# A change to a kernel

A Trainium2 kernel in Tile. Each change is traced through the code before it is run; then its result is given, and at the end why.

## The inputs

The reference program's inputs, by name, type and shape:

~~~text
x: float32 [3125, 64]
src: int32 [100000]
dst: int32 [100000]
edge_attr_128: float32 [100000, 128]
edge_attr_64: float32 [100000, 64]
edge_type_32: int32 [100000]
L0_gnn_relation_weight: float32 [32, 64, 64]
L0_gnn_res_w1: float32 [64, 64]
L0_gnn_res_w2: float32 [64, 64]
L2_gnn_W_f: float32 [256, 64]
L2_gnn_b_f: float32 [64]
L2_gnn_W_s: float32 [256, 64]
L2_gnn_b_s: float32 [64]
L3_gnn_W1l: float32 [64, 320]
L3_gnn_b1l: float32 [320]
L3_gnn_W1r: float32 [64, 320]
L3_gnn_b1r: float32 [320]
L3_gnn_att1: float32 [5, 64]
L3_gnn_bias1: float32 [64]
L3_gnn_W2l: float32 [64, 320]
L3_gnn_b2l: float32 [320]
L3_gnn_W2r: float32 [64, 320]
L3_gnn_b2r: float32 [320]
L3_gnn_att2: float32 [5, 64]
L3_gnn_bias2: float32 [64]
L3_gnn_Wfc: float32 [64, 64]
L3_gnn_bfc: float32 [64]
~~~

## The kernel

This version passes the check below. Parts that the changes do not touch are left out, as marked.

~~~python
from contextlib import ExitStack
from types import SimpleNamespace
import numpy as np
import concourse.bass as bass
import concourse.tile as tile
from concourse import mybir
from concourse.bass import ds
from concourse._compat import with_exitstack
F32 = mybir.dt.float32
I32 = mybir.dt.int32
I16 = mybir.dt.int16
U8 = mybir.dt.uint8
BF = mybir.dt.bfloat16
AF = mybir.ActivationFunctionType
OP = mybir.AluOpType
AX = mybir.AxisListType
ET = mybir.EngineType
PSUM = bass.MemoryType.PSUM
DRAM = bass.MemoryType.DRAM
P = 128
D = 64
R = 32
H = 5
T = 4
EC = T * P
UNROLL = 8
LN_EPS = 1e-5
NEG = -1e30
# ... lines 29 to 35 stand in the diff
MASK = 2.0 ** 100
@with_exitstack
def any_order(ctx: ExitStack, tc: tile.TileContext, a: dict, out: bass.AP):
    nc = tc.nc
    N = out.shape[0]
    NP = a["x"].shape[0]
    NB = NP // P
    NC = a["src"].shape[1]
    NBD = NB + 1
    WJ = -(-(NB * NC + UNROLL) // P)
    NW = WJ * P
    const = ctx.enter_context(tc.tile_pool(name="const", bufs=1))
    dram = ctx.enter_context(tc.tile_pool(name="dram", bufs=1, space=DRAM))
    iota_i = const.tile([P, P], I32)
    nc.gpsimd.iota(iota_i, pattern=[[1, P]], base=0, channel_multiplier=0)
    iota = const.tile([P, P], F32)
    nc.vector.tensor_copy(iota, iota_i)
    pcol_i = const.tile([P, 1], I32)
    nc.gpsimd.iota(pcol_i, pattern=[[0, 1]], base=0, channel_multiplier=1)
    pcol = const.tile([P, 1], F32)
    nc.vector.tensor_copy(pcol, pcol_i)
    ident = const.tile([P, P], F32)
    nc.vector.tensor_scalar(ident, iota, pcol, None, op0=OP.is_equal)
    neg_col = const.tile([P, 1], F32)
    nc.vector.memset(neg_col, NEG)
    bcol = const.tile([P, NBD], F32)
    nc.vector.tensor_scalar(bcol, iota[:, :NBD], float(P), None, op0=OP.mult)
    nc.vector.memset(bcol[:, NB:], -float(P))
    src = const.tile([P, NC, T], I32)
    nc.sync.dma_start(src, a["src"])
    dst = const.tile([P, NC, T], F32)
    wl = const.tile([1, 2, NW], I32)
    total = const.tile([1, 1], I32)
    deg = const.tile([P, NB], F32)
    x = const.tile([P, NB, D], F32)
    nc.sync.dma_start(x, a["x"].rearrange("(b p) d -> p b d", p=P))
    att_pool = ExitStack()
    att_ix = att_pool.enter_context(tc.tile_pool(name="att_ix", bufs=1))
    six = att_ix.tile([P, NC, T], I32)
    dix = att_ix.tile([P, NC, T], I32)
    table0 = dram.tile([R * NP, 2 * D], F32)
    with tc.tile_pool(name="prep", bufs=1) as prep, tc.tile_pool(name="prep_ps", bufs=1, space=PSUM) as pps:
# ... lines 78 to 83 left out
        nc.vector.tensor_scalar(typ_f, typ, float(NP), None, op0=OP.mult)
        nc.vector.tensor_tensor(six, typ_f, src, op=OP.add)
        nc.vector.tensor_tensor(typ_f, typ_f, dst, op=OP.add)
        nc.vector.tensor_scalar(dix, typ_f, 2.0, None, op0=OP.mult)
        HC = NC // 2
        rows_i = prep.tile([HC, 2, EC], I32)
        nc.scalar.dma_start(rows_i, a["dst_rows"].rearrange("(h p) k -> p h k", p=HC))
        rows = prep.tile([HC, 2, EC], F32)
        nc.vector.tensor_copy(rows, rows_i)
        ends = prep.tile([HC, 2, 2], F32)
        nc.vector.tensor_reduce(ends[:, 0, :], rows, AX.X, OP.min)
        nc.vector.tensor_reduce(ends[:, 1, :], rows, AX.X, OP.max)
        eps_ = pps.tile([P, 2, NC], F32)
        for s in range(2):
            for h in range(2):
                nc.tensor.transpose(eps_[:, s, h * HC:(h + 1) * HC], ends[:, s, h:h + 1].to_broadcast([HC, P]),
                                    ident[:HC, :HC])
# ... lines 101 to 103 left out
        nc.vector.tensor_scalar(lo, pcol, float(P), None, op0=OP.mult)
        hi = prep.tile([P, 1], F32)
        nc.vector.tensor_scalar(hi, lo, float(P), None, op0=OP.add)
# ... lines 107 to 141 left out
        step = prep.tile([P, NB], F32)
# ... lines 143 to 150 left out
        wt = prep.tile([P, WJ], F32)
# ... lines 152 to 165 left out
    def item_regs(i, u):
        def load(row, engines, top):
            return nc.values_load(wl[0:1, row, ds(i + u, 1)], engines=engines, min_val=0, max_val=top,
                                  skip_runtime_bounds_check_because="the list is clamped")
# ... lines 170 to 172 left out
    def gather(pool, ix, c, tables, width, tag):
        it = pool.tile([P, T], I32, tag=tag + "_ix")
        nc.gpsimd.tensor_copy(it, ix[:, ds(c, 1), :].rearrange("p o t -> p (o t)"))
        g = pool.tile([P, T, width], F32, tag=tag)
        for t in range(T):
            nc.gpsimd.indirect_dma_start(
                out=g[:, t, :], out_offset=None, in_=tables,
                in_offset=bass.IndirectOffsetOnAxis(ap=it[:, t:t + 1], axis=0))
        return g
# ... lines 182 to 185 left out
        m = work.tile([P, T, P], F32, tag="ends")
# ... lines 187 to 189 left out
    def ends_t_of(work, psum, m, mask):
# ... lines 191 to 197 left out
        neg = work.tile([P, T, P], F32, tag="neg")
        nc.scalar.activation(neg, pt, AF.Identity, bias=neg_col, scale=-NEG)
        return mt, neg
    def new_max(work, psum, logits, h, neg, old, new):
# ... lines 202 to 204 left out
        junk = work.tile([P, T, P], F32, tag="junk", bufs=2)
# ... lines 206 to 230 left out
    def transposed(pool, psum, v):
        vt = pool.tile([D + 1, NP], F32, tag="vt")
        nc.vector.memset(vt[D:D + 1, :], 1.0)
        for b0 in range(0, NB, 4):
            n = min(4, NB - b0)
            pv = psum.tile([D, 4, P], F32, tag="pv", bufs=2)
# ... lines 237 to 240 left out
    with tc.tile_pool(name="t0", bufs=1) as t0, tc.tile_pool(name="t0w", bufs=3) as t0w, \
            tc.tile_pool(name="t0p", bufs=4, space=PSUM) as t0p:
        xt = t0.tile([D, NP], F32)
# ... lines 244 to 247 left out
        for b in range(NB):
            st = t0w.tile([P, R, 2 * D], F32)
# ... lines 250 to 259 left out
    with tc.tile_pool(name="a0", bufs=1) as a0:
# ... lines 261 to 265 left out
        with tc.tile_pool(name="w0", bufs=3) as work, tc.tile_pool(name="p0", bufs=1, space=PSUM) as psum:
            def attention(c, b):
                gs = gather(work, six, c, table0, 2 * D, "gs")
                gd = gather(work, dix, c, halves, D, "gd")
                ef = work.tile([P, T, D], F32)
                nc.sync.dma_start(ef, a["ef64"][ds(c, 1)].rearrange("o p t d -> (o p) t d"))
                m = ends_of(work, c, b)
                mt, neg = ends_t_of(work, psum, m, True)
# ... lines 274 to 276 left out
                att = work.tile([P, T, 1], F32)
# ... lines 278 to 291 left out
                po = psum.tile([P, D + 2], F32)
# ... lines 293 to 299 left out
        with tc.tile_pool(name="n0", bufs=1) as work, tc.tile_pool(name="n0w", bufs=3) as roll, \
                tc.tile_pool(name="np0", bufs=2, space=PSUM) as psum:
# ... lines 302 to 328 left out
    with tc.tile_pool(name="a1", bufs=1) as a1:
# ... lines 330 to 340 left out
        with tc.tile_pool(name="w1", bufs=4) as work, tc.tile_pool(name="p1", bufs=4, space=PSUM) as psum:
            for step_ in range(4):
# ... lines 343 to 345 left out
                def propagate(c, b):
                    g = gather(work, src, c, table1, D, "g")
                    m = ends_of(work, c, b)
                    po = psum.tile([P, D], F32)
# ... lines 350 to 357 left out
        with tc.tile_pool(name="n1", bufs=1) as work:
            nc.vector.tensor_tensor(x, x, y, op=OP.add)
            layernorm(work, x, x)
    with tc.tile_pool(name="a2", bufs=1) as a2:
# ... lines 362 to 372 left out
        with tc.tile_pool(name="n2", bufs=1) as work, tc.tile_pool(name="np2", bufs=2, space=PSUM) as psum:
# ... lines 374 to 382 left out
        with tc.tile_pool(name="w2", bufs=3) as work, tc.tile_pool(name="p2", bufs=2, space=PSUM) as psum:
            def convolve(c, b):
# ... lines 385 to 408 left out
                po = psum.tile([P, D], F32)
# ... lines 410 to 414 left out
        with tc.tile_pool(name="n2b", bufs=1) as work:
# ... lines 416 to 419 left out
    HD = H * D
    K = D + 1
    with tc.tile_pool(name="a3", bufs=1) as a3:
# ... lines 423 to 429 left out
        for layer in (1, 2):
# ... lines 431 to 436 left out
            bias = a3.tile([P, D], F32)
# ... lines 438 to 445 left out
            with tc.tile_pool(name="n3", bufs=1) as work, tc.tile_pool(name="n3w", bufs=3) as roll, \
                    tc.tile_pool(name="np3", bufs=2, space=PSUM) as psum:
                vt = transposed(work, psum, x if layer == 1 else hid)
                for b in range(NB):
# ... lines 450 to 453 left out
                    xl = roll.tile([P, HD], F32)
# ... lines 455 to 463 left out
            with tc.tile_pool(name="w3", bufs=2) as work, tc.tile_pool(name="p3", bufs=1, space=PSUM) as psum:
                def attend(c, b):
                    g = gather(work, src, c, table3, HD, "g")
                    m = ends_of(work, c, b)
                    mt, neg = ends_t_of(work, psum, m, True)
# ... lines 469 to 489 left out
                    po = psum.tile([P, H, K], F32)
# ... lines 491 to 498 left out
            with tc.tile_pool(name="n3b", bufs=1) as work:
# ... lines 500 to 512 left out
        with tc.tile_pool(name="n4", bufs=1) as work, tc.tile_pool(name="np4", bufs=2, space=PSUM) as psum:
# ... lines 514 to 528 left out
class Background:
    def __init__(self, lanes=1, rest=0):
        self.tasks, self.lanes, self.rest = [], lanes, rest
    def add(self, *tasks):
        self.tasks += [[task, 0] for task in tasks]
    def add_next(self, *tasks):
        self.tasks[self.lanes:self.lanes] = [[task, 0] for task in tasks]
    def step(self, n=1):
        for _ in range(n):
            for entry in self.tasks[:self.lanes]:
                if entry[1]:
                    entry[1] -= 1
                    continue
                got = next(entry[0], self)
                if got is self:
                    self.tasks.remove(entry)
                elif got:
                    entry[1] = self.rest
# ... lines 547 to 549 left out
    def step(self, n=1):
        for _ in range(n):
            for stream in self.streams:
                stream.step()
# ... lines 554 to 556 left out
def split(nc, hi, mid, lo, v, r1):
    for _ in split_steps(nc, hi, mid, lo, v, r1):
        pass
# ... lines 560 to 562 left out
    nc.vector.tensor_tensor(r1, v, hi, op=OP.subtract)
# ... lines 564 to 566 left out
    nc.vector.tensor_tensor(lo, r1, mid, op=OP.subtract)
    yield 1
def rsqrt_steps(nc, y, v, t, n_steps=4):
    nc.vector.tensor_scalar(t.bitcast(I32), v.bitcast(I32), 1, None, op0=OP.arith_shift_right)
# ... lines 571 to 588 left out
def in_order(ctx: ExitStack, tc: tile.TileContext, a: dict, out: bass.AP, s0, stop=None):
    nc = tc.nc
    N = out.shape[0]
    NP = a["x"].shape[0]
    NB = NP // P
    NC = a["src"].shape[1]
    NG = NC // G
    E = s0.E
    x, src, rel, pcols, ident, ident_b, high = s0.x, s0.src, s0.rel, s0.pcols, s0.ident, s0.ident_b, s0.high
    const = ctx.enter_context(tc.tile_pool(name="const", bufs=1))
    dram = ctx.enter_context(tc.tile_pool(name="dram", bufs=1, space=DRAM))
    RUNS = some_blocks(NB)
    ones3 = const.tile([P, P], BF)
    nc.vector.memset(ones3, 0.0)
    nc.vector.memset(ones3[:3], 1.0)
    third, fifth = (const.tile([P, 1], F32, name=f"over{k}") for k in (3, 5))
    over_i = const.tile([P, 1], I32)
    for v, k in ((third, 21846.0), (fifth, 13108.0)):
        nc.vector.tensor_scalar(over_i, pcols[:, 0:1], k, None, op0=OP.mult)
        nc.vector.tensor_scalar(over_i, over_i, 16, None, op0=OP.arith_shift_right)
        nc.vector.tensor_copy(v, over_i)
    def window_regs(engines, g):
        _, regs = nc.values_load_multi_w_load_instructions(
            s0.win[0:1, g * G:(g + 1) * G], engines=engines, min_val=0, max_val=N - 1,
            skip_runtime_bounds_check_because="every edge ends in a node")
        return regs
    def gather(out_, table, index, c, t):
        if c * EC + t * P < E:
            nc.gpsimd.indirect_dma_start(out=out_, out_offset=None, in_=table,
                                         in_offset=bass.IndirectOffsetOnAxis(ap=index[:, c, t:t + 1], axis=0))
        else:
            nc.gpsimd.memset(out_, 0)
    def norm_steps(pool, v, b0, b1, o, more=None):
# ... lines 622 to 641 left out
        for i in range(n):
            nc.vector.tensor_scalar(o[:, b0 + i, :], v[:, b0 + i, :], mv[:, i, 0:1], rs[:, 0, i:i + 1],
                                    op0=OP.subtract, op1=OP.mult)
# ... lines 645 to 647 left out
        nc.sync.dma_start(out[:full * P].rearrange("(b p) d -> p b d", p=P), v[:, :full, :])
        if N % P:
            nc.sync.dma_start(out[full * P:], v[:N % P, full, :])
    def rows_of(t, b0, b1):
        return t[b0 * P:b1 * P].rearrange("(b p) d -> p b d", p=P)
    table0, sums0 = s0.table0, s0.sums0
    dinv = const.tile([P, NB], F32)
    dinv2 = const.tile([P, NB], F32)
    steps = ExitStack()
    l1 = steps.enter_context(tc.tile_pool(name="l1", bufs=1))
    parts0 = l1.tile([P, NB, 3, D], BF)
    c8 = l1.tile([P, NB, NP], U8)
    for b in (0, NB - 1):
        nc.vector.memset(c8[:, :, b * P:(b + 1) * P], 0.0)
# ... lines 662 to 762 stand in the diff
            for t in range(T):
                nc.tensor.transpose(pl[:, t, :], grp[g]["rep"][:, t].rearrange("p j n -> p (j n)"), ident)
            grp[g]["pl"] = pl
        def masks(g):
# ... lines 767 to 775 stand in the diff
            s = grp[g]
            res = s["res"]
            pt = work.tile([P, T, P], F32, bufs=1)
            nc.vector.tensor_tensor_reduce(pt.rearrange("p t e -> p (t e)"), s["pl"].rearrange("p t e -> p (t e)"),
                                           s["neg"], 1.0, high, OP.add, OP.min, res[:, D:D + 1])
            nc.scalar.activation(pt, pt, AF.Exp, bias=res[:, D:D + 1], scale=-1.0, accum_out=res[:, D + 1:D + 2])
            s["pt"] = pt
        def turn_back(g):
            pb = psum.tile([P, T, P], F32)
            for t in range(T):
                nc.tensor.transpose(pb[:, t, :], grp[g]["pt"][:, t, :], ident)
            pw = work.tile([P, T, P], F32, bufs=1)
            nc.scalar.activation(pw, pb, AF.Copy)
            grp[g]["pw"] = pw
        def gather_up(g):
# ... lines 791 to 804 stand in the diff
        def finish0(b0, b1):
            n = b1 - b0
            v = bgp.tile([P, 2, 6, SW], F32, name="v")[:, :, :n]
            w = bgp.tile([P, 2, 6], F32, name="w")[:, :, :n]
            d = bgp.tile([P, 2, 6], F32, name="d")[:, :, :n]
            hs = bgp.tile([P, 6, 2, D], F32)
            xb = x[:, b0:b1, :]
            yield from [None] * 8
            for i in range(2):
                nc.scalar.dma_start(v[:, i], rows_of(sums0[i], b0, b1))
            yield from [None] * 8
            nc.vector.tensor_tensor(d[:, 0], v[:, 0, :, D], v[:, 1, :, D], op=OP.min)
            yield
            nc.vector.tensor_tensor(w, d[:, 0:1].to_broadcast([P, 2, n]), v[:, :, :, D], op=OP.subtract)
# ... lines 819 to 829 left out
            nc.vector.tensor_tensor(w, w, d[:, 1:2].to_broadcast([P, 2, n]), op=OP.mult)
            yield
            for i in range(2):
                nc.vector.tensor_tensor(v[:, i, :, :D], v[:, i, :, :D], w[:, i, :, None].to_broadcast([P, n, D]), op=OP.mult)
# ... lines 834 to 840 left out
            for b in range(b0, b1):
                pt = psum.tile([P, P], F32, tag="bg")
                nc.tensor.transpose(pt, hs[:, b - b0].rearrange("p s d -> p (s d)"), ident)
                yield 1
                ht = bgp.tile([P, P], F32)
                nc.scalar.activation(ht, pt, AF.Copy)
                yield 1
                pr = psum.tile([P, 2, D], F32, tag="bg")
                nc.tensor.matmul(pr, ht, res_w, start=True, stop=True)
                yield 1
                q = bgp.tile([P, 2, D], F32)
                nc.scalar.activation(q, pr, AF.Copy, scale=0.01)
# ... lines 853 to 858 left out
            cnt = d[:, 0]
            nc.vector.tensor_tensor(cnt, v[:, 0, :, D + 2], v[:, 1, :, D + 2], op=OP.add)
            yield
            nc.vector.tensor_scalar(d[:, 1], cnt, 1.0, None, op0=OP.max)
            yield
            di = dinv[:, b0:b1]
            yield from norm_steps(bgp, x, b0, b1, x, more=(d[:, 1], di))
            nc.vector.scalar_tensor_tensor(di, cnt, 0.0, di, op0=OP.is_gt, op1=OP.mult)
            yield
            nc.vector.tensor_tensor(dinv2[:, b0:b1], di, di, op=OP.mult)
            yield
            y = hs[:, :n, 0, :]
            nc.vector.tensor_tensor(y, xb, di[:, :, None].to_broadcast([P, n, D]), op=OP.mult)
            yield
# ... lines 873 to 878 stand in the diff
            g = i // 2 - 1
            if i + 2 < NPR:
                load(i + 2)
# ... lines 882 to 895 stand in the diff
            bg.step()
            if i % 2 == 0 and g >= 0:
                softmax(g)
            bg.step()
            if i + 1 < NPR:
# ... lines 901 to 913 stand in the diff
                turn_back(g)
            if i % 2 and g >= 0:
# ... lines 916 to 921 stand in the diff
        steps.close()
        return
    def loads(pool, name, shape, src_ap, eng=None):
        t = pool.tile(shape, F32, name=name)
        (eng or nc.sync).dma_start(t, src_ap)
        return t
    def weight_steps(room, w2, b3, parts, cols):
        a1, a2, a3, bs = parts
        r1 = room.tile([P, cols], F32, name="r1", tag=f"r1_{cols}")
        lo = room.tile([P, cols], BF, name="lo", tag=f"lo_{cols}")
        yield from split_steps(nc, a1, a2, lo, w2, r1)
        nc.vector.tensor_copy(a3[:D], a1[:D])
        nc.vector.tensor_copy(a3[D:], lo[D:])
        yield
        b_p = [room.tile([3, cols], BF, name=f"b_p{i}", tag=f"b_p{i}_{cols}") for i in range(3)]
        yield from split_steps(nc, *b_p, b3, r1[:3])
        nc.vector.memset(bs, 0.0)
        nc.vector.tensor_scalar(bs[:3], b_p[0], ident[:3, 0:1], None, op0=OP.mult)
        yield
        for i in (1, 2):
            nc.vector.scalar_tensor_tensor(bs[:3], b_p[i], ident[:3, i:i + 1], bs[:3], op0=OP.mult, op1=OP.add)
            yield
    def weight_tiles(pool, cols, name):
        return [pool.tile([P, cols], BF, name=f"{name}{i}") for i in range(4)]
    def stack_steps(psum, vp, i, vt, bufs=1):
        pt = psum.tile([P, 2, P], BF, name="pvt", tag="bg", bufs=bufs)
# ... lines 948 to 950 left out
        nc.scalar.activation(vt, pt, AF.Copy)
        yield 1
    def part_steps(vp, v, r1):
        yield from split_steps(nc, vp[:, :, 0, :], vp[:, :, 1, :], vp[:, :, 2, :], v, r1)
        nc.vector.tensor_copy(vp[:, :, 3, :], vp[:, :, 0, :])
        yield 1
    def product(ps, vt, w):
        nc.tensor.matmul(ps, vt[:, 0, :], w[0], start=True, stop=False)
        nc.tensor.matmul(ps, vt[:, 0, :], w[1], start=False, stop=False)
        nc.tensor.matmul(ps, vt[:, 1, :], w[2], start=False, stop=False)
        nc.tensor.matmul(ps, ones3, w[3], start=False, stop=True)
    D2 = 2 * D
    HD = H * D
    K2 = D + 2
    HC = H * K2
    GW = D + 3 * HC // 2
    HN = H * W
    table2 = dram.tile([NP, D2], F32)
    win2 = dram.tile([NP * 3, D], I32)
    sums2 = [dram.tile([NP, D], F32, name=f"sums2_{i}") for i in range(2)]
    sums3 = [[dram.tile([NP * H, SW], F32, name=f"sums3_{layer}{i}") for i in range(2)] for layer in (1, 2)]
    KEEP = 2
    with tc.tile_pool(name="a1", bufs=1) as a1, tc.tile_pool(name="w1", bufs=3) as work, \
            tc.tile_pool(name="b1", bufs=1) as bgp, tc.tile_pool(name="p1", bufs=1, space=PSUM) as psum, \
# ... lines 975 to 977 left out
        parts = [parts0, a1.tile([P, NB, 3, D], BF, name="parts1")]
        keep = a1.tile([P, KEEP, NB, P], BF)
        wp = weight_tiles(a1, 2 * D2, "cgw")
        bg = Background(2)
# ... lines 982 to 993 left out
        def norm2(b0, b1):
            yield from norm_steps(bgp, x, b0, b1, x)
            vp = bgp.tile([P, 6, 4, D], BF, name="vp", bufs=2)
            r1 = bgp.tile([P, 6, D], F32, name="vr1", bufs=2)
# ... lines 998 to 1028 left out
        def sum_up(k):
            old = parts[k // NB % 2]
            cv = cvs.pop(k)
            ps = psum.tile([P, 3, D], F32, bufs=3)
# ... lines 1033 to 1037 left out
        def after_steps(k):
            step, b = divmod(k, NB)
            ps = pss.pop(k)
# ... lines 1041 to 1051 left out
        def after(k, all_of_it=False):
# ... lines 1053 to 1089 left out
    def weights3(room, layer):
        s = gat[layer - 1]
        att = room.tile([P, H, D], F32, name="att")
# ... lines 1093 to 1125 left out
    def pre3(pool, psum, layer, v, b0, b1):
# ... lines 1127 to 1130 left out
        r1 = pool.tile([P, 6, D], F32, name="vr1")
        yield from part_steps(vp[:, :n], v[:, b0:b1, :], r1[:, :n])
        for i in range(n):
# ... lines 1134 to 1136 left out
            row = pool.tile([P, 3, HC // 2], I32, name="row")
# ... lines 1138 to 1154 left out
    with tc.tile_pool(name="w2", bufs=2) as work, tc.tile_pool(name="b2", bufs=1) as bgp, \
            tc.tile_pool(name="p2", bufs=2, space=PSUM) as psum, ExitStack() as order:
# ... lines 1157 to 1164 left out
        st, grp = {}, {}
        ends, starts = Background(), Background()
        bg = Streams(ends, starts)
        for layer in (1, 2):
            starts.add(weights3(bgp, layer))
        def group(g):
            relr = work.tile([P, G * EC], I16)
# ... lines 1172 to 1176 left out
            nc.vector.tensor_scalar(m3, s["relr"], third, None, op0=OP.is_equal)
# ... lines 1178 to 1181 left out
        def load(c):
            g = c // G
            if c % G == 0:
                group(g)
            et = work.tile([P, T, P], F32, bufs=5)
            nc.sync.dma_start(et, a["ef128T"][:, c, :].rearrange("k (t e) -> k t e", t=T))
            gz = work.tile([P, T, D2], F32, bufs=6)
            for t in range(T):
                gather(gz[:, t, :], table2, src, c, t)
            xw = wins2[c % len(wins2)]
            nc.sync.dma_start(xw[:75], win2[ds(grp[g]["ends"][c % G] * 3, 75)])
            st[c] = dict(et=et, gz=gz, xw=xw)
# ... lines 1194 to 1221 left out
        def gather_up(c):
            g = grp[c // G]
            j = c % G
            if j == 0:
                po = psum.tile([P, D], F32)
                g["po"] = po
            for t in range(T):
                nc.tensor.matmul(g["po"][j * 32:(j + 1) * 32, :], g["m"][:, j, t, :], st[c]["gate"][:, t, :],
                                 start=(t == 0), stop=(t == T - 1))
# ... lines 1231 to 1234 left out
            nc.vector.tensor_copy(res, s["po"])
# ... lines 1236 to 1286 left out
    K = D + 1
# ... lines 1288 to 1293 left out
    def attend(layer):
        s3 = gat[layer - 1]
        v = x if layer == 1 else hid
        with tc.tile_pool(name="w3", bufs=2) as work, tc.tile_pool(name="b3", bufs=1) as bgp, \
                tc.tile_pool(name="p3", bufs=1, space=PSUM) as psum, tc.manual_schedule():
# ... lines 1299 to 1307 left out
            bias = bgp.tile([P, D], F32)
            nc.sync.dma_start(bias, a[f"gat_bias{layer}"].to_broadcast([P, D]))
            st, grp = {}, {}
            ends, starts = Background(rest=3), Background(rest=3)
# ... lines 1312 to 1314 left out
            def group(g):
                relr = work.tile([P, G * EC], I16)
                nc.sync.dma_start(relr, s0.rel_d[g * G:(g + 1) * G].rearrange("(o j) k -> o (j k)", o=1).to_broadcast([P, G * EC]))
                m3 = work.tile([P, G * EC], BF)
                neg = work.tile([P, G * EC], BF)
# ... lines 1320 to 1325 left out
            def load(c):
                if c % G == 0:
                    group(c // G)
                gx = work.tile([P, T, GW], I32, bufs=7)
                for t in range(T):
                    gather(gx[:, t, :], s3.table, src, c, t)
                xw = wins3[c % len(wins3)]
                nc.sync.dma_start(xw[:75], s3.win[ds(grp[c // G]["ends"][c % G] * 3, 75)])
                st[c] = dict(gx=gx, xw=xw)
# ... lines 1335 to 1359 left out
            def spread(c):
                rep = work.tile([P, T, W, H], F32)
# ... lines 1362 to 1366 left out
                    nc.tensor.transpose(pl[:, t, :], st[c]["rep"][:, t].rearrange("p n h -> p (n h)"), ident)
                st[c]["pl"] = pl
            def softmax(c):
                s, j = st[c], c % G
                res = work.tile([HN, SW], F32, bufs=6)
# ... lines 1372 to 1377 left out
            def turn_back(c):
# ... lines 1379 to 1381 left out
                pw = work.tile([P, T, HN], F32)
                nc.scalar.activation(pw, pb, AF.Copy)
                st[c]["pw"] = pw
            def gather_up(c):
                s = st[c]
                po = psum.tile([HN, D], F32, name="po", tag="back")
                gxf = s["gx"].bitcast(F32)
                for t in range(T):
                    nc.tensor.matmul(po, s["pw"][:, t, :], gxf[:, t, :D], start=(t == 0), stop=(t == T - 1))
# ... lines 1391 to 1395 left out
            def finish3(b0, b1):
# ... lines 1397 to 1433 left out
                for i in range(n):
# ... lines 1435 to 1447 left out
                    at = bgp.tile([P, 3, P], F32, name="at")
# ... lines 1449 to 1456 left out
                    po = psum.tile([P, D], F32, name="po3", tag="ends")
# ... lines 1458 to 1472 left out
            def last(b0, b1):
                n = b1 - b0
                vp = bgp.tile([P, RUN3, 4, D], BF, name="vp")
                r1 = bgp.tile([P, RUN3, D], F32, name="vr1")
# ... lines 1477 to 1485 left out
                yield from norm_steps(bgp, x, b0, b1, x)
# ... lines 1487 to 1493 left out
            for i in range(-AHEAD, NC + 3):
                at = lambda off: 0 <= i + off < NC
                if at(AHEAD):
                    load(i + AHEAD)
# ... lines 1498 to 1533 left out
                while runs and i - 2 >= done_after(N, E, runs[0][1]):
                    ends.add(finish3(*runs.pop(0)))
# ... lines 1536 to 1540 left out
            finish(hid)
            return
@with_exitstack
def gnn_stack_kernel(ctx: ExitStack, tc: tile.TileContext, a: dict, out: bass.AP, edges, stop=None):
    nc = tc.nc
    N = out.shape[0]
    NP = a["x"].shape[0]
    NB = NP // P
    NC = a["src"].shape[1]
    HC = NC // 2
    const = ctx.enter_context(tc.tile_pool(name="lists", bufs=1))
    dram = ctx.enter_context(tc.tile_pool(name="lists_d", bufs=1, space=DRAM))
    s = SimpleNamespace(E=edges)
    s.rel_d = dram.tile([NC, EC], I16, name="rel_d")
# ... lines 1555 to 1581 stand in the diff
    nc.vector.memset(s.high, HIGH)
    s.x = const.tile([P, NB, D], F32, name="x")
# ... lines 1584 to 1629 stand in the diff
            t = prep.tile([HC, 2, EC], I32, name=name)
            nc.scalar.dma_start(t, rows.rearrange("(p h) k -> p h k", h=2))
            return t
        r = load("r", a["dst_rows_up"][:NC])
        nxt = load("nxt", a["dst_rows_up"][1:])
        typ = load("typ", a["type_rows"])
        least = prep.tile([HC, 2], F32)
        nc.scalar.dma_start(least, a["least"].rearrange("(p h) -> p h", h=2))
        r0 = r[:, :, 0:1]
        win_i = prep.tile([HC, 2, 1 + T], I32)
        nc.vector.tensor_copy(win_i[:, :, 0:1], r0)
        start = prep.tile([HC, 2, T], F32)
        nc.vector.tensor_scalar(start, r.rearrange("p h (t e) -> p h t e", t=T)[:, :, :, 0], float(NP - 8), None,
                                op0=OP.min)
        nc.vector.tensor_scalar(win_i[:, :, 1:], start, float(R), None, op0=OP.mult)
# ... lines 1645 to 1649 left out
        nc.vector.tensor_tensor(rel, r, r0.to_broadcast([HC, 2, EC]), op=OP.subtract)
        rel_i = prep.tile([HC, 2, EC], I16)
# ... lines 1652 to 1654 left out
        for h in range(2):
            nc.vector.tensor_tensor(trel[:, h].rearrange("p (t e) -> p t e", t=T), r[:, h].rearrange("p (t e) -> p t e", t=T),
                                    start[:, h, :, None].to_broadcast([HC, T, P]), op=OP.subtract)
# ... lines 1658 to 1666 left out
        nc.vector.tensor_scalar(real, r, float(PAD), None, op0=OP.is_lt)
        nc.vector.scalar_tensor_tensor(b2, rel, float(W), real, op0=OP.is_ge, op1=OP.mult)
# ... lines 1669 to 1672 left out
        nc.vector.tensor_scalar(gap, nxt[:, :, 0], float((NB - 1) * P - 1), None, op0=OP.min)
        nc.vector.tensor_tensor(gap, gap, first, op=OP.subtract)
        nc.vector.scalar_tensor_tensor(bad[:, :, 0], gap, float(W - 1), bad[:, :, 0], op0=OP.is_gt, op1=OP.add)
        nc.vector.scalar_tensor_tensor(bad[0:1, 0, 0:1], first[0:1, 0:1], float(P - 1), bad[0:1, 0, 0:1], op0=OP.is_gt, op1=OP.add)
# ... lines 1677 to 1682 left out
        nb_ps = psum.tile([1, 1], F32, tag="ps")
        nc.tensor.matmul(nb_ps, bad_c, ones, start=True, stop=True)
        nc.vector.tensor_scalar(bad_i, nb_ps, 1.0, None, op0=OP.min)
        nc.vector.scalar_tensor_tensor(trel, trel, float(R), typ, op0=OP.mult, op1=OP.add)
        key_i = prep.tile([HC, 2, EC], I16)
# ... lines 1688 to 1699 left out
        nc.vector.scalar_tensor_tensor(s.six, s.src, float(R), etype, op0=OP.mult, op1=OP.add)
# ... lines 1701 to 1706 left out
        nc.vector.scalar_tensor_tensor(s.hi_key, rel_f, float(NB), tmp, op0=OP.mult, op1=OP.add)
# ... lines 1708 to 1717 left out
def lay_out(inputs):
# ... lines 1719 to 1749 left out
    up = np.concatenate([dst, PAD + np.arange((nch + 1) * EC - e, dtype=dst.dtype)])
# ... lines 1751 to 1791 left out
~~~

## The check

Each version is built for the chip and then run in the instruction-level simulator with its race detector on. The run must end, and the outputs must be finite and agree with the reference within bounds. A version can fail by a data race, a semaphore race, a deadlock, NaN or inf, wrong values, a read of memory that it has not written, or a refusal by the build. The simulator fills memory that was never written with NaN and refuses most reads of bytes that still belong to an earlier tile. Tile gives a tile its slot at its first write; tiles of one tag take their slots in the order in which the code first writes them, while other ready work may be reordered; a deadlock over slots is found when the kernel is built.

## Change 1, to the kernel above

~~~diff
--- before.py
+++ after.py
@@ -29,7 +29,6 @@
 BIG = 4096.0
 W = 25
 G = 4
-RW = 2 * D + 32
 SW = D + 4
 PAD = 4096
 HIGH = 1e29
@@ -662,101 +661,97 @@
     with tc.tile_pool(name="w0", bufs=2) as work, tc.tile_pool(name="b0", bufs=1) as bgp, \
             tc.tile_pool(name="p0", bufs=1, space=PSUM) as psum, tc.manual_schedule():
         NPR = NC // 2
-        st, grp = {}, {}
+        st, grp, cnt = {}, {}, {}
         bg = Background()
         res_w = bgp.tile([P, 2, D], F32)
         nc.vector.memset(res_w, 0.0)
         for i in range(2):
             nc.scalar.dma_start(res_w[i * D:(i + 1) * D, i, :], a["res_w"][i * D:(i + 1) * D])
+        p32_far = bgp.tile([P, 1], F32)
+        nc.vector.tensor_scalar(p32_far, pcols[:, 3:4], -MASK, None, op0=OP.mult)
         def load(p):
-            key = work.tile([P, 2 * EC], I16, bufs=3)
+            key = work.tile([P, 2 * EC], I16)
             nc.scalar.dma_start(key, s0.key_d[2 * p:2 * p + 2].rearrange("(o j) k -> o (j k)", o=1).to_broadcast([P, 2 * EC]))
-            ef = work.tile([P, 2, T, D], F32, bufs=3)
+            ef = work.tile([P, 2, T, D], F32)
             nc.scalar.dma_start(ef, a["ef64"][2 * p:2 * p + 2].rearrange("j p t d -> p j t d"))
-            gss, wts = [], []
-            for c in (2 * p, 2 * p + 1):
+            gs = work.tile([P, 2, T, 2 * D], F32, bufs=5)
+            wts = []
+            for jj in range(2):
+                c = 2 * p + jj
                 _, regs = nc.values_load_multi_w_load_instructions(
                     s0.wins[0:1, c, :], engines=[ET.SP], min_val=0, max_val=(NP - 8) * R,
                     skip_runtime_bounds_check_because="the list is clamped")
-                wt = work.tile([P, T, 2, 96], I32, bufs=4)
+                wt = work.tile([P, T, 2, 2 * D], F32, bufs=4)
                 for t in range(T):
-                    nc.sync.dma_start(wt[:, t], table0[ds(regs[t], 2 * P), 0:96].rearrange("(k p) w -> p k w", p=P))
-                gs = work.tile([P, T, RW], I32, bufs=10)
+                    nc.sync.dma_start(wt[:, t], table0[ds(regs[t], 2 * P)].rearrange("(p k) w -> p k w", k=2))
                 for t in range(T):
-                    gather(gs[:, t, :], table0, s0.six, c, t)
-                gss.append(gs)
+                    gather(gs[:, jj, t, :], table0, s0.six, c, t)
                 wts.append(wt)
-            st[p] = dict(key=key, ef=ef, gs=gss, wt=wts)
+            st[p] = dict(key=key, ef=ef, gs=gs, wt=wts)
             if p % 2 == 0:
                 relr = work.tile([P, EC], I16)
                 nc.scalar.dma_start(relr, s0.rel_d[2 * p:2 * p + G, None, :].to_broadcast([G, 32, EC]))
                 att = work.tile([P, T, G], F32)
                 grp[p // 2] = dict(relr=relr, att=att, gs=[])
-            grp[p // 2]["gs"] += gss
+            grp[p // 2]["gs"].append(gs)
         def ends_of(p):
-            oh = work.tile([P, 2, 2 * EC], BF)
-            for k in range(2):
-                nc.vector.tensor_scalar(oh[:, k], st[p]["key"], pcols[:, k:k + 1], None, op0=OP.is_equal)
-            st[p]["oh"] = oh
-        def sources_of(p):
-            st[p]["cnt"] = []
-            for c in (2 * p, 2 * p + 1):
-                lo1 = work.tile([P, T, P], BF)
-                nc.vector.tensor_tensor(lo1, s0.iota_b[:, None, :].to_broadcast([P, T, P]),
-                                        s0.lo_key[:, c, :, None].to_broadcast([P, T, P]), op=OP.is_equal)
-                hi1 = work.tile([P, T, W * NB], BF)
-                for t in range(T):
-                    nc.vector.tensor_scalar(hi1[:, t, :], s0.iota_w, s0.hi_key[:, c, t:t + 1], None, op0=OP.is_equal)
-                st[p]["cnt"].append((lo1, hi1))
+            st[p]["oh"] = []
+            for jj in range(2):
+                oh = work.tile([P, 2, EC], F32, bufs=3)
+                for k in range(2):
+                    nc.vector.tensor_scalar(oh[:, k], st[p]["key"][:, jj * EC:(jj + 1) * EC], pcols[:, 1 + k:2 + k], None,
+                                            op0=OP.is_equal)
+                st[p]["oh"].append(oh)
         def project(p):
             s = st[p]
             gd = psum.tile([P, 2, T, D], F32, bufs=2)
             for jj in range(2):
-                wtb = s["wt"][jj].bitcast(BF)
+                nc.tensor.matmul(gd[:, jj], ident, s["ef"][:, jj], start=True, stop=False)
                 for t in range(T):
                     for k in range(2):
-                        for i in range(3):
-                            nc.tensor.matmul(gd[:, jj, t, :], s["oh"][:, k, jj * EC + t * P:jj * EC + (t + 1) * P],
-                                             wtb[:, t, k, i * D:(i + 1) * D],
-                                             start=(k == 0 and i == 0), stop=(k == 1 and i == 2))
-            tr = psum.tile([P, 2, T, D], F32)
-            for jj in range(2):
-                gsb = s["gs"][jj].bitcast(BF)
-                for i in range(3):
-                    nc.tensor.matmul(tr[:, jj], s0.minus_b, gsb[:, :, i * D:(i + 1) * D], start=(i == 0), stop=(i == 2))
-            s["gd"], s["tr"] = gd, tr
+                        nc.tensor.matmul(gd[:, jj, t, :], s["oh"][jj][:, k, t * P:(t + 1) * P],
+                                         s["wt"][jj][:, t, k, :D], start=False, stop=(k == 1))
+            s["gd"] = gd
         def tanh(p):
             s = st[p]
             th = work.tile([P, 2, T, D], F32)
-            nc.vector.tensor_tensor(th, s["gd"], s["ef"], op=OP.add)
-            nc.scalar.activation(th, th, AF.Tanh)
+            nc.scalar.activation(th, s["gd"], AF.Tanh)
             s["th"] = th
         def times(p):
             s = st[p]
-            nc.vector.tensor_tensor(s["th"], s["th"], s["tr"], op=OP.mult)
+            nc.vector.tensor_tensor(s["th"], s["th"], s["gs"][:, :, :, :D], op=OP.mult)
         def sums(p):
             j = p % 2 * 2
             nc.vector.tensor_reduce(grp[p // 2]["att"][:, :, j:j + 2].rearrange("p t j -> p j t"), st[p]["th"], AX.X, OP.add)
-        def count_edges(p, jj):
-            c = 2 * p + jj
-            lo1, hi1 = st[p]["cnt"][jj]
-            if c % G == 0:
-                grp[p // 2]["ends"] = window_regs([ET.DVE, ET.Activation], p // 2)
-            end = grp[p // 2]["ends"][c % G]
-            for h, (n0, n1) in enumerate(((0, 13), (13, W))):
-                pc = psum.tile([P, 13 * NB], F32, bufs=2)
+        def sources_of(c):
+            lo1 = work.tile([P, T, P], BF)
+            hi1 = work.tile([P, T, W * NB], BF)
+            for t in range(T):
+                nc.vector.tensor_scalar(lo1[:, t, :], s0.iota_i, s0.lo_key[:, c, t:t + 1], None, op0=OP.is_equal)
+                nc.vector.tensor_scalar(hi1[:, t, :], s0.iota_w, s0.hi_key[:, c, t:t + 1], None, op0=OP.is_equal)
+            cnt[c] = lo1, hi1
+        def count_edges(c):
+            lo1, hi1 = cnt[c]
+            cnt[c] = []
+            for n0, n1 in ((0, 13), (13, W)):
+                pc = psum.tile([P, 13 * NB], F32, bufs=3)
                 pv = pc[:, :(n1 - n0) * NB]
                 for t in range(T):
                     nc.tensor.matmul(pv, lo1[:, t, :], hi1[:, t, n0 * NB:n1 * NB], start=(t == 0), stop=(t == T - 1))
-                pv = pv.rearrange("p (n s) -> p s n", s=NB)
-                if h == 0:
+                cnt[c].append((n0, n1, pv.rearrange("p (n s) -> p s n", s=NB)))
+        def keep_counts(c):
+            if c % G == 0:
+                grp[c // G]["ends"] = window_regs([ET.DVE, ET.Activation], c // G)
+            end = grp[c // G]["ends"][c % G]
+            for n0, n1, pv in cnt.pop(c):
+                if n0 == 0:
                     c0 = c8[:, :, ds(end, 1)]
                     nc.vector.tensor_tensor(c0, c0, pv[:, :, 0:1], op=OP.add)
                     pv, n0 = pv[:, :, 1:], 1
                 nc.scalar.activation(c8[:, :, n0:][:, :, ds(end, n1 - n0)], pv, AF.Copy)
         def spread(g):
             rep = work.tile([P, T, G, 32], F32, bufs=1)
-            nc.scalar.activation(rep, grp[g]["att"][:, :, :, None].to_broadcast([P, T, G, 32]), AF.Copy)
+            nc.scalar.activation(rep, grp[g]["att"][:, :, :, None].to_broadcast([P, T, G, 32]), AF.Copy, scale=-1.0)
             grp[g]["rep"] = rep
         def turn(g):
             pl = psum.tile([P, T, P], F32)
@@ -767,9 +762,9 @@
             s = grp[g]
             res = work.tile([P, SW], F32)
             neg = work.tile([P, EC], BF, bufs=1)
-            nc.vector.tensor_scalar(neg, s["relr"], pcols[:, 2:3], MASK, op0=OP.not_equal, op1=OP.mult)
+            nc.scalar.activation(neg, s["relr"], AF.Abs, scale=MASK, bias=p32_far)
             junk = work.tile([P, EC], BF, bufs=1)
-            nc.vector.tensor_scalar(junk, s["relr"], pcols[:, 2:3], 0.0, op0=OP.is_equal, op1=OP.add,
+            nc.vector.tensor_scalar(junk, s["relr"], pcols[:, 3:4], 0.0, op0=OP.is_equal, op1=OP.add,
                                     accum_out=res[:, D + 2:D + 3])
             s["res"], s["neg"] = res, neg
         def softmax(g):
@@ -791,14 +786,14 @@
             s = grp[g]
             po = psum.tile([P, D], F32, tag="pl")
             for j in range(G):
-                gf = s["gs"][j].bitcast(F32)
+                gf = s["gs"][j // 2][:, j % 2]
                 for t in range(T):
-                    nc.tensor.matmul(po[j * 32:(j + 1) * 32, :], s["pw"][:, t, j * 32:(j + 1) * 32], gf[:, t, 96:],
+                    nc.tensor.matmul(po[j * 32:(j + 1) * 32, :], s["pw"][:, t, j * 32:(j + 1) * 32], gf[:, t, D:],
                                      start=(t == 0), stop=(t == T - 1))
             s["po"] = po
         def put(g):
             s = grp.pop(g)
-            nc.vector.tensor_copy(s["res"][:, :D], s["po"])
+            nc.scalar.activation(s["res"][:, :D], s["po"], AF.Copy)
             ends = window_regs([ET.SP], g)
             for j in range(G):
                 nc.sync.dma_start(sums0[j % 2][ds(ends[j], W), :D + 3], s["res"][j * 32:j * 32 + W, :D + 3])
@@ -873,6 +868,7 @@
             yield from split_steps(nc, *(parts0[:, b0:b1, i, :] for i in range(3)), y, hs[:, :n, 1, :])
         load(0)
         ends_of(0)
+        sources_of(0)
         load(1)
         runs = list(RUNS)
         for i in range(NPR + 2):
@@ -882,14 +878,17 @@
             if i % 2 == 0 and g >= 0:
                 spread(g)
                 masks(g)
-            bg.step(2)
+            bg.step()
             if i < NPR:
-                sources_of(i)
                 project(i)
+                sources_of(2 * i + 1)
+            bg.step()
             if i % 2 == 0 and g >= 0:
                 turn(g)
             if i % 2 and g >= 0:
                 gather_up(g)
+            if i < NPR:
+                count_edges(2 * i)
             bg.step()
             if i < NPR:
                 tanh(i)
@@ -901,13 +900,17 @@
                 ends_of(i + 1)
             bg.step()
             if i < NPR:
-                count_edges(i, 0)
+                keep_counts(2 * i)
                 bg.step()
                 times(i)
                 bg.step()
-                count_edges(i, 1)
+                count_edges(2 * i + 1)
+                if i + 1 < NPR:
+                    sources_of(2 * i + 2)
                 bg.step()
                 sums(i)
+                bg.step()
+                keep_counts(2 * i + 1)
                 st.pop(i)
             bg.step()
             if i % 2 == 0 and g >= 0:
@@ -916,6 +919,7 @@
                 put(g)
                 while runs and (g + 1) * G >= done_after(N, E, runs[0][1]):
                     bg.add(finish0(*runs.pop(0)))
+            bg.step()
         Streams(bg).finish()
     if stop == "L0":
         finish(x)
@@ -1555,27 +1559,26 @@
     s.key_d = dram.tile([NC, EC], I16, name="key_d")
     win_d = dram.tile([NC, 1 + T], I32)
     first_d = dram.tile([NC], F32)
-    s.table0 = dram.tile([NP * R, RW], I32, name="table0")
+    s.table0 = dram.tile([NP * R, 2 * D], F32, name="table0")
     s.sums0 = [dram.tile([NP, SW], F32, name=f"sums0_{i}") for i in range(2)]
     bad_i = const.tile([1, 1], I32)
     pcol_i = const.tile([P, 1], I32)
     nc.gpsimd.iota(pcol_i, pattern=[[0, 1]], base=0, channel_multiplier=1)
     s.iota_i = const.tile([P, P], I16, name="iota_i")
     nc.gpsimd.iota(s.iota_i, pattern=[[1, P]], base=0, channel_multiplier=0)
-    s.pcols = const.tile([P, 3], F32, name="pcols")
+    s.pcols = const.tile([P, 4], F32, name="pcols")
     nc.vector.tensor_copy(s.pcols[:, 0:1], pcol_i)
-    nc.vector.tensor_scalar(s.pcols[:, 1:2], pcol_i, float(P), None, op0=OP.add)
+    nc.vector.tensor_scalar(s.pcols[:, 1:2], pcol_i, 2.0, None, op0=OP.mult)
+    nc.vector.tensor_scalar(s.pcols[:, 2:3], pcol_i, 2.0, 1.0, op0=OP.mult, op1=OP.add)
     p32_i = const.tile([P, 1], I32)
     nc.vector.tensor_scalar(p32_i, pcol_i, 31, None, op0=OP.bitwise_and)
-    nc.vector.tensor_copy(s.pcols[:, 2:3], p32_i)
+    nc.vector.tensor_copy(s.pcols[:, 3:4], p32_i)
     s.ident = const.tile([P, P], F32, name="ident")
     nc.vector.tensor_scalar(s.ident, s.iota_i, s.pcols[:, 0:1], None, op0=OP.is_equal)
     s.ident_b = const.tile([P, P], BF, name="ident_b")
     nc.vector.tensor_scalar(s.ident_b, s.iota_i, s.pcols[:, 0:1], None, op0=OP.is_equal)
     s.minus_b = const.tile([P, P], BF, name="minus_b")
     nc.vector.tensor_scalar(s.minus_b, s.ident, -1.0, None, op0=OP.mult)
-    s.iota_b = const.tile([P, P], BF, name="iota_b")
-    nc.vector.tensor_copy(s.iota_b, s.iota_i)
     s.iota_w = const.tile([P, W * NB], I16, name="iota_w")
     nc.gpsimd.iota(s.iota_w, pattern=[[1, W * NB]], base=0, channel_multiplier=0)
     s.high = const.tile([P, 1], F32, name="high")
@@ -1584,46 +1587,51 @@
     s.src = const.tile([P, NC, T], I32, name="src")
     s.rel = const.tile([P, NC, T], BF, name="rel")
     s.six = const.tile([P, NC, T], I32, name="six")
-    s.lo_key = const.tile([P, NC, T], BF, name="lo_key")
+    s.lo_key = const.tile([P, NC, T], F32, name="lo_key")
     s.hi_key = const.tile([P, NC, T], F32, name="hi_key")
     s.win = const.tile([1, NC], I32, name="win")
     s.wins = const.tile([1, NC, T], I32, name="wins")
     with ExitStack() as es:
         one = es.enter_context(tc.tile_pool(name="t0", bufs=1))
         psum = es.enter_context(tc.tile_pool(name="t0p", bufs=2, space=PSUM))
-        def stacked(src_ap, cols, name, step):
-            parts = [one.tile([P, cols], BF, name=f"{name}{i}") for i in range(3)]
-            with tc.tile_pool(name=name, bufs=2) as room:
-                for c0 in range(0, cols, step):
-                    cs = slice(c0, c0 + step)
-                    v = room.tile([P, step], F32)
-                    nc.sync.dma_start(v, src_ap[:, cs])
-                    r1 = room.tile([P, step], F32)
-                    split(nc, *(q[:, cs] for q in parts), v, r1)
-            return parts
-        wh, wm, wlo = stacked(a["rel_w2"], R * D, "wr", 1024)
-        w3 = one.tile([P, R * D], BF)
-        nc.vector.tensor_copy(w3[:D, :], wh[:D, :])
-        nc.vector.tensor_copy(w3[D:, :], wlo[D:, :])
         nc.scalar.dma_start(s.x, a["x"].rearrange("(b p) d -> p b d", p=P))
-        xh, xm, xl = stacked(a["xT2"], NP, "xt", 640)
-        nc.vector.tensor_copy(xl[D:, :], xh[D:, :])
-        nc.vector.tensor_copy(xh[D:, :], xm[D:, :])
-        rows = es.enter_context(tc.tile_pool(name="t0w", bufs=2))
+        wh, wm, w3 = (one.tile([P, R * D], BF, name=f"w{i}") for i in range(3))
+        with tc.tile_pool(name="tw", bufs=2) as room:
+            for c0 in range(0, R * D, 1024):
+                cs = slice(c0, c0 + 1024)
+                v = room.tile([P, 1024], F32)
+                nc.sync.dma_start(v, a["rel_w2"][:, cs])
+                r1 = room.tile([P, 1024], F32)
+                split(nc, wh[:, cs], wm[:, cs], w3[:, cs], v, r1)
+                nc.vector.tensor_copy(w3[:D, cs], wh[:D, cs])
+        rows = es.enter_context(tc.tile_pool(name="t0w", bufs=3))
+        few = es.enter_context(tc.tile_pool(name="tx", bufs=2))
+        XB = 5
         for b in range(NB):
-            row = rows.tile([P, R, RW], I32)
-            row_b = row.bitcast(BF)
-            nc.vector.tensor_copy(row.bitcast(F32)[:, :, 96:], s.x[:, b, None, :].to_broadcast([P, R, D]))
+            if b % XB == 0:
+                n = min(XB, NB - b) * P
+                v = few.tile([P, XB * P], F32)
+                nc.sync.dma_start(v[:, :n], a["xT2"][:, b * P:b * P + n])
+                xh, xl, xm = (few.tile([P, XB * P], BF, name=f"x{i}") for i in range(3))
+                r1 = few.tile([P, XB * P], F32)
+                up, low = (slice(0, D), slice(0, n)), (slice(D, P), slice(0, n))
+                for part, q in ((up, xh), (low, xl)):
+                    nc.scalar.activation(q[part], v[part], AF.Copy)
+                    nc.vector.tensor_tensor(r1[part], v[part], q[part], op=OP.subtract)
+                nc.scalar.activation(xm[up], r1[up], AF.Copy)
+                nc.scalar.activation(xh[low], r1[low], AF.Copy)
+                nc.vector.tensor_tensor(xl[up], r1[up], xm[up], op=OP.subtract)
+            row = rows.tile([P, R, 2 * D], F32)
+            nc.vector.tensor_copy(row[:, :, D:], s.x[:, b, None, :].to_broadcast([P, R, D]))
             ps = psum.tile([P, R, D], F32)
-            bs = slice(b * P, (b + 1) * P)
+            bs = slice(b % XB * P, (b % XB + 1) * P)
             for c0 in range(0, R * D, 512):
                 cs = slice(c0, c0 + 512)
                 po = ps.rearrange("p r d -> p (r d)")[:, cs]
                 nc.tensor.matmul(po, xh[:, bs], wh[:, cs], start=True, stop=False)
                 nc.tensor.matmul(po, xh[:, bs], wm[:, cs], start=False, stop=False)
                 nc.tensor.matmul(po, xl[:, bs], w3[:, cs], start=False, stop=True)
-            r1 = rows.tile([P, R, D], F32)
-            split(nc, row_b[:, :, 0:D], row_b[:, :, D:2 * D], row_b[:, :, 2 * D:3 * D], ps, r1)
+            nc.scalar.activation(row[:, :, :D], ps, AF.Copy)
             nc.sync.dma_start(s.table0[b * P * R:(b + 1) * P * R].rearrange("(p r) w -> p r w", p=P), row)
         prep = es.enter_context(tc.tile_pool(name="order", bufs=1))
         def load(name, rows):
~~~

### Trace

1. The diff, hunk by hunk:
- `RW` is removed; table rows become `2 * D` F32.
- In pool `w0`, `key` and `ef` drop from 3 slots to 2. `gs` becomes a pair tile with 5 slots, `wt` becomes F32 with 4 slots, and `oh` becomes a per-chunk F32 tile with 3 slots. `p32_far` is new.
- `project` puts `ef` into `gd` through `ident`, and `tr` is gone. `pc` gets 3 slots. Counting splits into `sources_of`, `count_edges` and `keep_counts`.
- `spread` gains `scale=-1.0`. `masks` builds `neg` with `nc.scalar.activation(... AF.Abs ...)`. `put` copies `po` on ScalarE.
- The loop order changes.
- Setup: `pcols` has 4 columns, `lo_key` is F32, and `iota_b` is gone.
- The table build splits x in groups of `XB = 5` blocks and writes F32 sums.

2. Window layout. `table0[ds(regs[t], 2 * P)].rearrange("(p k) w -> p k w", k=2)` puts row 2p+k on partition p. `ends_of` compares with `pcols[:, 1 + k:2 + k]`, which setup fills with 2p and 2p+1. Layout and one-hot agree.

3. Does the second `start=True` in `gd` spoil the first half? `gd` is 2·4·64·4 = 2048 bytes, one bank. The `jj = 1` start clears the written-bits of the whole bank. By then every `jj = 0` matmul has been issued, and the Trainium skill's PSUM page says that such a start clears bits, not data. PE matmuls complete in order, so half 0 keeps its sums. Inside one `jj`, the `ident` matmul covers all 256 columns and the others add to it.

4. Banks in `p0`: `gd` 2, `pc` 3, `pl` (shared with `po`) 1, `pb` 1, `bg` 1, which makes 8. `tr` gave up the bank that `pc` takes. The `pc` slots: two for chunk 2i, then `keep_counts(2 * i)` precedes `count_edges(2 * i + 1)`, and `keep_counts(2 * i + 1)` precedes the next iteration's count. They rotate.

5. Values. The old `tr` was minus gs. The new product is positive, and `spread` multiplies by -1, so `pl` is the same. `neg` is |2^100·rel − 2^100·p32|: exactly 0 on a match, at least 2^100 otherwise, and above `HIGH` = 1e29. The minimum and the exponential act as before. The table puts sums in `:D` and x in `D:`, matching `wt[..., :D]`, `gs[..., :D]` and `gf[:, t, D:]`.

6. The x split: `xh` = [h; m] and `xl` = [l; h]; `w3` = [wh; wlo]. The old code built the same stacks. The group index `b % XB` and the width `n` agree, also for a short last group. The writers of `lo_key` are left out, so its new dtype cannot be followed further than its F32 use as a pointer scalar, which is legal.

7. Space in `w0`, per partition: `gs` 25600 to 20480, `wt` 12288 to 16384, `oh` 8192 to 12288, `ef` minus 2048, `key` minus 2048. The net of these is about 1 KiB less.

8. `ef` with 2 slots: `load(i + 2)` at iteration i needs the slot of `ef(i)`, read by `project(i)` further down. The DMA is issued from ScalarE and the reader is TensorE. `project(i)` needs `oh(i)`, `wt(i)` and the `gd` slot freed by `tanh(i - 2)`, all asked for before this `load`. The single `bg.step()` between them follows ScalarE work of earlier steps in the printed part of `finish0`. ScalarE stalls for a while and PE goes on; no cycle appears there. `key(i)` was last read by `ends_of(i)` one iteration earlier.

9. `oh` with 3 slots: `ends_of(1)` takes one free slot and one released by `project(0)`, which stands earlier in the loop. `gs` with 5 pairs: pair 2g+5 is loaded at i = 2g+3 and waits for `gather_up(g)` in that iteration. The gathers sit on GpSimd and the reader on PE, so they can wait across engines.

10. `relr`: is its slot free when the next group loads? The tag has the pool's 2 slots. `load(0)` writes group 0's tile, and `load(2)` at i = 0 writes group 1's. At i = 2, `load(4)` runs first and issues `nc.scalar.dma_start(relr, ...)` for group 2, which needs group 0's slot. Group 0's readers are in `masks(0)`; g = 2//2 − 1 = 0, so it runs in this same iteration, below `load`.

11. Formerly both readers were `nc.vector.tensor_scalar`, so the ScalarE-issued DMA waited for VectorE, which could proceed. Now one reader is `nc.scalar.activation(neg, s["relr"], AF.Abs, ...)`. The Trainium skill's DMA page says that a DMA's semaphore wait is held on the issuing sequencer before dispatch. With the block under `tc.manual_schedule()` and the written order kept on ScalarE, the DMA stands in front of the activation whose completion frees its slot. That is a cycle on a single queue, closed at i = 2 for any `NPR` above 4.

12. Could anything break that cycle? The copy for group 2 is not guarded by another slot, and nothing moves `masks(g)` ahead of `load(i + 2)`. Only a scheduler that lets the ready activation overtake the blocked DMA would. The name `manual_schedule` suggests the written order per engine, but its rule is not printed, so this escape stays open.

13. Remaining places. `put` on ScalarE reads `po` after `gather_up`, and its SP store follows it. `p32_far` is written by VectorE before the first `masks`. `lo1` and `hi1` with 2 slots: chunk 2i+2 reuses chunk 2i's, read by the earlier `count_edges(2 * i)`. `cnt` inside `finish0` is a local name and does not clobber the dictionary.

14. Weighing: arithmetic, layouts and banks agree. The one fault found is the `relr` slot: the load on ScalarE's queue waits for the `Abs` activation behind it on the same queue. A slot deadlock at build is the forecast, with the reservation of step 12.

Verdict before the run: it deadlocks (chance of passing: 36 in 100).

### Result

The version deadlocked.

~~~text
DeadlockException: Deadlock detected!
Tile gs_1342 (needed by I-1359, InstDMACopy from kernel.py::616) is waiting for a slot of tag 'gs' (without tag= or offset=, a tile's tag is its name) of pool 'w0' (bufs=5); all of that tag's slots are held by gs_1043, gs_1175, gs_765, gs_841, gs_898.
Tile relr_1228 (needed by I-1229, InstDMACopy from kernel.py::693) is waiting for a slot of tag 'relr' (without tag= or offset=, a tile's tag is its name) of pool 'w0' (bufs=2); all of that tag's slots are held by relr_818, relr_951.
Tile wt_1352 (needed by I-1353, InstDMACopy from kernel.py::686) is waiting for a slot of tag 'wt' (without tag= or offset=, a tile's tag is its name) of pool 'w0' (bufs=4); all of that tag's slots are held by wt_1053, wt_1079, wt_1185, wt_1211.
If the tiles on a line above must be live at the same time, raise bufs= for their tag or give some of them another tag.
  line 1796, in kernel: with tile.TileContext(nc) as tc:
~~~

## Trying a fix

Steps 10 and 11 found it: `relr_1228`, wanted by DMA I-1229, is group 2's tile; `relr_818` and `relr_951` are groups 0 and 1. The waits of `gs_1342` and `wt_1352` belong to `load(5)`, further on. Issuing the copy from SP ends the self-wait without another slot.

~~~diff
--- before.py
+++ after.py
@@ -691,5 +691,5 @@
             if p % 2 == 0:
                 relr = work.tile([P, EC], I16)
-                nc.scalar.dma_start(relr, s0.rel_d[2 * p:2 * p + G, None, :].to_broadcast([G, 32, EC]))
+                nc.sync.dma_start(relr, s0.rel_d[2 * p:2 * p + G, None, :].to_broadcast([G, 32, EC]))
                 att = work.tile([P, T, G], F32)
                 grp[p // 2] = dict(relr=relr, att=att, gs=[])
~~~

SP can now wait while ScalarE passes `load(4)` and reaches the `Abs` of `masks(0)`, which needs nothing from SP issued after that copy. The `key` and `ef` copies stay on ScalarE, but their last readers are VectorE and TensorE. No space is added. The risk is SP holding back later `wt` loads and stores, through left-out steps of `finish0`, or a fault in values that the deadlock hid. Chance of passing: 80 in 100.

The patched version stopped with an error in the simulator.

~~~text
RuntimeError: I-958: start=False matmul into gd_954 outside an open accumulation group in that PSUM bank (none started, already stopped, or the data belongs to another group): missing start=True?
~~~

### A second try, on top of the first

The deadlock is gone, and a second fault that it hid now shows. The simulator refuses I-958, a `start=False` matmul into `gd_954`. The numbering suggests the first product of `t = 1` in the first `project`: after `gd_954` come the `ident` matmul with `start=True, stop=False`, the `t = 0` products for `k = 0` and `k = 1`, then I-958. The `ident` matmul opens one group over all four `t`, but the new `stop=(k == 1)` ends it after `t = 0`, so `t = 1` finds it already stopped. The old code opened a group for each `t`. One stop, on the last product of each `jj`, is needed; four narrower `ident` matmuls would also do, but give up the single load of `ef`. The other printed groups the change touches start and stop on the same columns.

~~~diff
--- before.py
+++ after.py
@@ -711,5 +711,5 @@
                     for k in range(2):
                         nc.tensor.matmul(gd[:, jj, t, :], s["oh"][jj][:, k, t * P:(t + 1) * P],
-                                         s["wt"][jj][:, t, k, :D], start=False, stop=(k == 1))
+                                         s["wt"][jj][:, t, k, :D], start=False, stop=(t == T - 1 and k == 1))
             s["gd"] = gd
         def tanh(p):
~~~

Each `jj` now has one group: `ident` opens it, seven products add inside it, and the eighth ends it. `jj = 0` is closed before `jj = 1` starts in the same bank, and the cleared bits leave its sums alone. The risk is that the closing product names only the last 64 columns, should the check follow columns and not the bank; I-958's refusal speaks for the bank. Later faults in values may still be hidden. Chance of passing: 80 in 100.

The patched version passed the check.

The runs confirm both patches: the first removed the deadlock, and with the second the version passed, though not run on a chip. They cure both faults for the check; `stop` has no observable effect on trn2 hardware by the Trainium skill's PSUM page, so the second only quiets the check: on such a chip the sums in `gd` would be the same without it. The second try names the price of four narrower `ident` matmuls wrongly: `ef` would still be loaded by one DMA, and only the single matmul that puts it into `gd` would be given up. Given up: SP issues the `relr` copy, so its later `wt` loads and `sums0` stores can wait behind it for `masks(g)`.

## Why change 1 failed

The deciding rule, from the code and the first message: a request for a slot must not stand, on an in-order engine, ahead of the instruction on that engine that frees the slot. Before the change both readers of `relr` were `nc.vector.tensor_scalar`, so VectorE could release the slot while ScalarE waited.

The second rule comes from the simulator: for matmuls like those into `gd`, which all write the same 128 partitions, a `start=False` matmul needs a group still open in its bank, and a `stop` on part of the columns ends the group for all of them. The old `project` was protected because each `t` had its own start and stop on the same 64 columns.

On a chip. The build stops while the instructions are being ordered, so no program exists and nothing reaches a chip.

The trace in hindsight. The forecast of a deadlock was right, and steps 10 and 11 decided it. The result settles the doubt of step 12: the blocked DMA was not overtaken. Step 9 saw the `gs` wait at i = 3, which the message lists; the `wt` wait was not traced. The first patch left both alone and the deadlock went, so they were consequences. Step 3 followed the start flags and the sums but not `stop=(k == 1)`, so the one fault that step 14 counts was not the only one: the first patched version ran into the second. Step 6 left the writers of `lo_key` open, and step 8 rested partly on unprinted lines of `finish0`; the patched version passed with both.

To carry over. When a reader of a rotated tile moves to another engine under a manual schedule, check whether that engine also issues the load that refills the tag. If it does, each use of the old tile on that engine must stand before the load that needs its slot. Otherwise move the load to an engine where the wait closes no longer cycle, or give the tag another slot where there is room. When one wide start replaces several narrow ones, move the stop to the last matmul of the whole group.
